# More one-hot row fetches per loop body in the GNN edge layer: six instead of four, with new step tables for SP, DVE, PE, ACT and Pool

A Trainium2 kernel in raw Bass, reviewed for correctness before it was run.

## The reference

~~~python
import numpy as np
import jax
import jax.numpy as jnp
def _softmax(x, axis=-1):
    return jax.nn.softmax(x, axis=axis)
def _gelu(x):
    return jax.nn.gelu(x, approximate=True)
def _silu(x):
    return jax.nn.silu(x)
def _sigmoid(x):
    return jax.nn.sigmoid(x)
def _layernorm(x, axis=-1, eps=1e-05):
    m = jnp.mean(x, axis=axis, keepdims=True)
    v = jnp.var(x, axis=axis, keepdims=True)
    return (x - m) / jnp.sqrt(v + eps)
def _scatter_add(tgt, idx, src, axis=0):
    return tgt.at[idx].add(src)
def _segment_sum(src, seg, n):
    return jax.ops.segment_sum(src, seg, n)
kernel_name = 'mk_gnn_preln_d1_gnn_r32_c5feb2'
def setup_inputs(seed: int=0):
    np.random.seed(seed)
    _w = jnp.asarray
    def _rec_inputs():
        import jax
        import jax.numpy as jnp
        _gk = jax.random.key(seed)
        x = -0.000202 + 1 * jax.random.normal(jax.random.fold_in(_gk, 1), (3125, 128), jnp.float32)
        src = jax.random.randint(jax.random.fold_in(_gk, 2), (50000,), 0, 3125, jnp.int32)
        dst = jax.random.randint(jax.random.fold_in(_gk, 3), (50000,), 0, 3125, jnp.int32)
        _o = jnp.argsort(dst, stable=True)
        src = src[_o]
        dst = dst[_o]
        edge_type_16 = jax.random.randint(jax.random.fold_in(_gk, 12), (50000,), 0, 16, jnp.int32)
        node_type_8 = jax.random.randint(jax.random.fold_in(_gk, 13), (3125,), 0, 8, jnp.int32)
        return (x, src, dst, edge_type_16, node_type_8)
    x, src, dst, edge_type_16, node_type_8 = _rec_inputs()
    def _L0_gnn_setup():
        import jax, jax.numpy as jnp
        import numpy as np
        N_NODES = 50000
        N_EDGES = 20000
        D = 128
        N_RELS = 16
        N_NTYPES = 8
        key = jax.random.key(seed)
        ks = jax.random.split(key, 9)
        return {'feats': jax.random.normal(ks[0], (N_NODES, D), dtype=jnp.float32), 'W_edge': jax.random.normal(ks[1], (N_RELS, D, D), dtype=jnp.float32) / np.sqrt(D), 'b_edge': jax.random.normal(ks[2], (N_RELS, D), dtype=jnp.float32) * 0.02, 'W_node': jax.random.normal(ks[3], (N_NTYPES, D, D), dtype=jnp.float32) / np.sqrt(D), 'b_node': jax.random.normal(ks[4], (N_NTYPES, D), dtype=jnp.float32) * 0.02, 'src': jax.random.randint(ks[5], (N_EDGES,), 0, N_NODES, dtype=jnp.int32), 'dst': jax.random.randint(ks[6], (N_EDGES,), 0, N_NODES, dtype=jnp.int32), 'ntypes': jax.random.randint(ks[7], (N_NODES,), 0, N_NTYPES, dtype=jnp.int32), 'etypes': jax.random.randint(ks[8], (N_EDGES,), 0, N_RELS, dtype=jnp.int32)}
    _L0_gnn_all = _L0_gnn_setup()
    _L0_gnn_in = {k: v for k, v in _L0_gnn_all.items() if k in ('W_edge', 'b_edge', 'W_node', 'b_node')}
    del _L0_gnn_all
    return {'x': x, 'src': src, 'dst': dst, 'edge_type_16': edge_type_16, 'node_type_8': node_type_8, 'L0_gnn_W_edge': _L0_gnn_in['W_edge'], 'L0_gnn_b_edge': _L0_gnn_in['b_edge'], 'L0_gnn_W_node': _L0_gnn_in['W_node'], 'L0_gnn_b_node': _L0_gnn_in['b_node']}
def reference(x, src, dst, edge_type_16, node_type_8, L0_gnn_W_edge, L0_gnn_b_edge, L0_gnn_W_node, L0_gnn_b_node):
    import jax
    import jax.numpy as jnp
    def _L0_gnn_ref(feats, W_edge, b_edge, W_node, b_node, src, dst, ntypes, etypes):
        import jax, jax.numpy as jnp
        import numpy as np
        N_NODES = 50000
        N_EDGES = 20000
        D = 128
        N_RELS = 16
        N_NTYPES = 8
        N, d = feats.shape
        T = W_edge.shape[0]
        hW = jnp.einsum('nd,tdf->tnf', feats, W_edge) + b_edge[:, None, :]
        msg = hW[etypes, src]
        seg = dst * T + etypes
        counts = jax.ops.segment_sum(jnp.ones(msg.shape[0], dtype=msg.dtype), seg, num_segments=N * T)
        msg = msg / counts[seg][:, None]
        agg = jax.ops.segment_sum(msg, dst, num_segments=N)
        hN = jnp.einsum('nd,tdf->tnf', feats, W_node) + b_node[:, None, :]
        out = hN[ntypes, jnp.arange(N)] + agg
        return jax.nn.relu(out)
    h = jnp.maximum(_layernorm(x, axis=-1), 0.0)
    x = x + _L0_gnn_ref(h, L0_gnn_W_edge, L0_gnn_b_edge, L0_gnn_W_node, L0_gnn_b_node, src, dst, node_type_8, edge_type_16)
    return x
_drawn_inputs = setup_inputs
def setup_inputs(seed=0):
    import zlib
    import numpy as np
    out = dict(_drawn_inputs(seed))
    spreads = {}
    factors = {'L0_gnn_b_node': 7.548}
    for name, (base, spread) in spreads.items():
        noise = np.random.default_rng([zlib.crc32(name.encode()), seed]).standard_normal(out[name].shape)
        drawn = base * np.exp(spread * noise) if base else spread * noise
        out[name] = jnp.asarray(drawn.astype(out[name].dtype))
    for name, factor in factors.items():
        out[name] = (out[name] * factor).astype(out[name].dtype)
    return out
~~~

## The kernel before

This version passed the check below.

Parts that the change does not touch are left out, as marked.

~~~python
import concourse.bass as bass
from concourse import mybir
from contextlib import ExitStack
F32, F16, I32 = mybir.dt.float32, mybir.dt.float16, mybir.dt.int32
ALU = mybir.AluOpType
ACT = mybir.ActivationFunctionType
AX = mybir.AxisListType
def gnn_layer(nc, x, src, dst, etype, ntype, w_edge, b_edge, w_node, b_node, out):
    N, D = x.shape
    E = src.shape[0]
    R = w_edge.shape[0]
    K = w_node.shape[0]
    P = 128
    NB = (N + P - 1) // P
    SEG = 8
    NLAST = N - (NB - 1) * P
    NT = (E + P - 1) // P
    NTF = E // P
    ELAST = E - NTF * P
    CH = (NT + P - 1) // P
    TC = CH * P
    PAIRS = (NT + 1) // 2
    W = 24
    W0 = 14
    RING = 4 * P
    PPB = 8
    LATE = 3
    BODY = 4 * PPB
    ITERS = (PAIRS - LATE) // BODY
    assert PAIRS - LATE - ITERS * BODY == 1 and NB == 4 * ITERS + 1 and R * W <= 512
    AHEAD = 128
    H_SCALE = 4096.0
    MID = NB * P // 2
    assert MID <= 2048
    FETCH_PARTS = ((0, 9), (9, 17), (17, NB))
    PADTYPE = 64
    PER = BODY + 2
    QUADS = (NT + 3) // 4
    WQ = 44
    CB = 7
    CA = 5
    CITERS = QUADS // (2 * CB)
    assert CITERS * 2 * CB == QUADS and 2 * QUADS == PAIRS and CB * WQ <= 512
    CN = NB * P + WQ
    RCW = NB * R * P // P
    h_table = nc.dram_tensor("h_table", (NB * P, 2 * D), F16, kind="Internal").ap()
    cnt_table = nc.dram_tensor("cnt_table", (NB, R, P), F32, kind="Internal").ap()
    rc_table = nc.dram_tensor("rc_table", (NB, R, P), F32, kind="Internal").ap()
    ctx = ExitStack()
    with ctx:
        def sb(name, shape, dt):
            return ctx.enter_context(nc.sbuf_tensor(name, shape, dt))
        def ps(name, shape, dt=F32):
            return ctx.enter_context(nc.psum_tensor(name, shape, dt))
        def sem(name):
            return ctx.enter_context(nc.semaphore(name))
        xs = sb("xs", [P, NB, D], F32)
        hh = sb("hh", [P, NB, 2 * D], F16)
        union_a = sb("union_a", [P, 2 * R * P], F32)
        hf = union_a[:, 0:NB * D].rearrange("p (b d) -> p b d", d=D)
        Sn = union_a[:, :].rearrange("p (q t n) -> p q t n", q=2, t=R)
        union_b = sb("union_b", [P, 2 * R * P], F32)
        MROWS = 3 * CH + 1
# ... lines 64 to 101 left out
        S = sb("S", [P, R, RING + W], F32)
        G = sb("G", [P, 2 * (BODY + LATE), 2 * D], F16)
# ... lines 104 to 172 left out
        issuing = sem("issuing")
        gathered = [sem(f"gathered{u}") for u in range(BODY)]
        gathered_p = [sem(f"gathered_p{u}") for u in range(LATE)]
        staged = sem("staged")
        oh_ready = sem("oh_ready")
# ... lines 178 to 187 left out
        os_free = sem("os_free")
        row_in = [sem("row_in0"), sem("row_in1")]
        row_used = sem("row_used")
        count_set = sem("count_set")
        fetch_oh = sem("fetch_oh")
        fetch_mm = sem("fetch_mm")
        fetched = sem("fetched")
        stored = [sem("stored0"), sem("stored1")]
        g_src = sem("g_src")
        g_rows = [sem(f"g_rows{k}") for k in range(4)]
        g_vec = sem("g_vec")
        g_oh = sem("g_oh")
        g_mm = sem("g_mm")
        g_blk = sem("g_blk")
        g_rc = sem("g_rc")
        g_rcst = sem("g_rcst")
        FLAG_MAX = 1 << 20
        def sp_load_rc(sp, b, p):
            sp.wait_ge(scaled, b + 1)
            sp.dma_start(rcb[:, p, :, :].rearrange("p t n -> p (t n)"),
                         rc_table[bass.ds(b, 1)].rearrange("o t n -> o (t n)").to_broadcast([P, R * P])
                         ).then_inc(rc_in[p], 16)
        def sp_load_row(sp, b, p):
            sp.wait_ge(row_used, b + 1)
            tile = 2 * (LATE + PPB * b + PPB - 1) + 1
            sp.dma_start(src_row[:, p, :],
                         src[bass.ds(tile * P, P)].rearrange("(o e) -> o e", o=1).to_broadcast([P, P])
                         ).then_inc(row_in[p], 16)
        def dve_fetch(dve, b, p, use, part):
            if part == 0:
                dve.wait_ge(row_in[p], (use + 1) * 16)
                nc.vector.tensor_scalar(src_r16[:, p, :], src_row[:, p, :], float(-MID), None,
                                        ALU.add).then_inc(row_used, 1)
                dve.wait_ge(fetch_mm, b + 1)
                dve.wait_ge(row_used, b + 3)
            first, end = FETCH_PARTS[part]
            nc.vector.tensor_tensor(fetch[:, first:end, :],
                                    src_r16[:, p:p + 1, :].to_broadcast([P, end - first, P]),
                                    node_of[:, first:end, :], ALU.is_equal).then_inc(fetch_oh, 1)
        def pe_fetch(pe, b, part):
            pe.wait_ge(fetch_oh, 3 * b + part + 1)
            if part == 0:
                pe.wait_ge(fetched, b + 1)
            for k in range(*FETCH_PARTS[part]):
                last = nc.tensor.matmul(misc[:, 0:2 * D], fetch[:, k, :], hh[:, k, :],
                                        start=(k == 0), stop=(k == NB - 1))
            if part == 2:
                last.then_inc(fetch_mm, 1)
        def act_fetch(act, b, g):
            act.wait_ge(fetch_mm, b + 2)
            nc.scalar.activation(G[:, 2 * (PPB * g + PPB - 1) + 1, :], misc[:, 0:2 * D],
                                 ACT.Copy).then_inc(fetched, 1)
        def sp_store(sp, b, p, use, rows=P):
            sp.wait_ge(fin, b + 3)
            sp.dma_start(out[bass.ds(b * P, rows), :], os_[0:rows, p, :]).then_inc(stored[p], 16)
            sp.wait_ge(stored[p], (use + 1) * 16)
            sp.sem_inc(os_free, 1)
        def act_node(act, b, p):
            act.wait_ge(node_mm, b + 1)
            for k in range(K):
                last = nc.scalar.activation(dg[:, p, k, :], id16[:, :], ACT.Copy,
                                            scale=wmask[:, bass.ds(b, 1), k])
            last.then_inc(dg_ready, 1)
        def act_node_out(act, b, p):
            act.wait_ge(node_mm, b + 3)
            act.wait_ge(out_mm, b + 1)
            nc.scalar.activation(bs[0:40, p, :], bsel[0:40, bass.ds(b * P, P)], ACT.Copy)
            nc.scalar.activation(hN[:, p, :, :], node_ps[:, :, :], ACT.Copy,
                                 scale=1.0 / H_SCALE).then_inc(hn_ready, 1)
        def act_zero(act, b, r):
            act.wait_ge(scaled, b + 3)
            nc.scalar.activation(S[:, :, r * P:(r + 1) * P], zeros3, ACT.Copy).then_inc(zeroed, 1)
        def pe_node(pe, b, p):
            pe.wait_ge(dg_ready, b + 1)
            pe.wait_ge(hn_ready, b + 1)
            for half in range(2):
                kk = slice(half * K // 2, (half + 1) * K // 2)
                for part in range(2):
                    last = nc.tensor.matmul(node_ps[:, kk, :],
                                            hh[:, bass.ds(b, 1), part * D:(part + 1) * D].rearrange("p o d -> p (o d)"),
                                            dg[:, p, kk, :], start=(part == 0), stop=(part == 1))
            last.then_inc(node_mm, 1)
        def pe_out_node(pe, b, p, into=None, rows=P):
            into = out_ps if into is None else into
            pe.wait_ge(hn_ready, b + 2)
            if into is out_ps:
                pe.wait_ge(fin, b + 2)
            for k in range(K):
                nc.tensor.matmul(into[0:rows, 0:D], hN[:, p, k, 0:rows], w_all[:, R + k, :],
                                 start=(k == 0), stop=False)
            nc.tensor.matmul(into[0:rows, 0:D], bs[0:40, p, 0:rows], bias[0:40, :], start=False, stop=False)
        def pe_out_edge(pe, b, p, half, into=None, rows=P):
            into = out_ps if into is None else into
# ... lines 281 to 285 left out
            if half == 1:
                last.then_inc(out_mm, 1)
        def pe_out(pe, b, p):
            pe_out_node(pe, b, p)
            pe_out_edge(pe, b, p, 0)
            pe_out_edge(pe, b, p, 1)
        def dve_scale(dve, b, p, r, use, rows=P):
            dve.wait_ge(rc_in[p], (use + 1) * 16)
            dve.wait_ge(out_mm, b + 1)
            if rows == P:
# ... lines 296 to 305 left out
        def windows(row, c0, n, engine):
# ... lines 307 to 313 left out
            return got
        def gather(pool, slot, index, done):
            nc.gpsimd.indirect_dma_start(
                out=G[:, slot, :], out_offset=None, in_=h_table[:, :],
                in_offset=bass.IndirectOffsetOnAxis(ap=index, axis=0)).then_inc(done, 16)
        block = ctx.enter_context(nc.Block())
        @block.sync
        def _(sp):
# ... lines 322 to 328 left out
            for k, c in enumerate((4, 0, 1, 2, 3)):
                sp.wait_ge(h_ready, k + 1)
                sp.dma_start(h_table[5 * c * P:5 * (c + 1) * P, :].rearrange("(b p) d -> p b d", p=P),
                             hh[:, 5 * c:5 * (c + 1), :]).then_inc(h_stored, 16)
            sp.dma_start(w_all[:, 0:R, :], w_edge.rearrange("t d f -> d t f")).then_inc(w_in, 16)
            sp.dma_start(w_all[:, R:R + K, :], w_node.rearrange("t d f -> d t f")).then_inc(w_in, 16)
            sp.wait_ge(consts, 2)
            sp.dma_start(bias[0:R, :], b_edge[:, :]).then_inc(w_in, 16)
            sp.dma_start(bias[32:32 + K, :], b_node[:, :]).then_inc(w_in, 16)
            sp.wait_ge(flag_ready, 1)
            bad = sp.value_load(flag[0:1, 0:1], min_val=0, max_val=FLAG_MAX)
            with sp.If(bad < 1):
                sp_load_row(sp, 0, 0)
                sp_load_row(sp, 1, 1)
                sp.wait_ge(cnt_ready, 1)
                sp.dma_start(cnt_table.rearrange("b t n -> t b n"),
                             cnt[:, 0:NB * P].rearrange("t (b n) -> t b n", n=P)).then_inc(cnt_moved, 16)
                sp.wait_ge(cnt_moved, 16)
                wide = "b t n -> (b t n)"
                sp.dma_start(rc_w, cnt_table.rearrange(wide).rearrange("(p c) -> p c", p=P)).then_inc(cnt_moved, 16)
                sp.wait_ge(rc_ready, 1)
                sp.dma_start(rc_table.rearrange(wide).rearrange("(p c) -> p c", p=P), rc_w).then_inc(rc_stored, 16)
                sp.wait_ge(rc_stored, 16)
                def body(i, first):
                    for g in range(4):
                        if not (first and g < 2):
                            sp_load_row(sp, 4 * i + g, g % 2)
                        sp_load_rc(sp, 4 * i + g, g % 2)
                        if not (first and g < 2):
                            sp_store(sp, 4 * i + g - 2, g % 2, 2 * i + g // 2 - 1)
                body(0, True)
                with sp.Fori(1, ITERS) as i:
                    body(i, False)
                sp_load_rc(sp, NB - 1, 0)
                for b in (NB - 3, NB - 2, NB - 1):
                    sp_store(sp, b, b % 2, b // 2, NLAST if b == NB - 1 else P)
            with sp.Else():
                def one(b, p, use, rows=P):
                    sp.wait_ge(g_rc, b + 1)
                    sp.dma_start(rc_table[bass.ds(b, 1)].rearrange("o t n -> (o t) n"),
                                 grc[:, :]).then_inc(g_rcst, 16)
                    sp.wait_ge(g_rcst, (b + 1) * 16)
                    sp_load_rc(sp, b, p)
                    sp_store(sp, b, p, use, rows)
                with sp.Fori(0, (NB - 1) // 2) as i:
                    one(2 * i, 0, i)
                    one(2 * i + 1, 1, i)
                one(NB - 1, 0, (NB - 1) // 2, NLAST)
            sp.wait_ge(stored[0], 16 * ((NB + 1) // 2))
            sp.wait_ge(stored[1], 16 * (NB // 2))
        @block.gpsimd
        def _(pool):
# ... lines 381 to 403 left out
            pool.wait_ge(h_stored, 16 * 5)
            for j in range(LATE):
                for a in range(2):
                    gather(pool, 2 * (BODY + j) + a, src_t[:, 2 * j + a:2 * j + a + 1], gathered_p[j])
            pool.wait_ge(flag_ready, 1)
            bad = pool.value_load(flag[0:1, 0:1], min_val=0, max_val=FLAG_MAX)
            pool.wait_ge(mask_ready, 1)
            with pool.If(bad < 1):
                def may_issue():
                    pool.sem_inc(issuing, 1)
                with pool.Fori(0, ITERS) as i:
                    for u in range(BODY):
                        if u % PPB == 0:
                            pool.wait_ge(pair_mm, LATE + BODY * i + u + PPB)
                        if u % (BODY // 2) == 0:
                            pool.wait_ge(staged, 2 * i + u // (BODY // 2) + 1)
                        if u % PPB == 0:
                            may_issue()
                        for a in range(1 if u % PPB == PPB - 1 else 2):
                            gather(pool, 2 * u + a, src_s[:, 2 * u + a:2 * u + a + 1], gathered[u])
                pool.wait_ge(pair_mm, LATE + BODY * ITERS + PPB)
                j = PAIRS - 1
                for a in range(2):
                    gather(pool, a, src_t[:, 2 * j + a:2 * j + a + 1], gathered[0])
            with pool.Else():
                for s in range(0, NB, SEG):
                    with pool.Fori(0, min(SEG, NB - s) * NT) as n:
                        pool.wait_ge(g_src, s * NT + n + 1)
                        pool.sem_inc(issuing, 1)
                        gather(pool, 0, src_s[:, 0:1], g_rows[s // SEG])
                        pool.wait_ge(g_rows[s // SEG], (n + 1) * 16)
        PARTS = [slice(0, 15), slice(15, NB)]
        @block.scalar
        def _(act):
            act.wait_ge(xpad_set, 1)
            nc.scalar.activation(vv[:, 1, :], vv[:, 1, :], ACT.Sqrt)
            row = 0
# ... lines 441 to 457 left out
            def relu(c):
                act.wait_ge(rstd_ready, 1 if c < 3 else 2)
                for b in range(5 * c, 5 * c + 5):
                    last = nc.scalar.activation(hf[:, b, :], xs[:, b, :], ACT.Relu, scale=rstd[:, b:b + 1],
                                                bias=nmr[:, b:b + 1])
                last.then_inc(relu_done, 1)
            def high(c):
                act.wait_ge(relu_done, c + 1)
                nc.scalar.activation(hh[:, 5 * c:5 * c + 5, 0:D], hf[:, 5 * c:5 * c + 5, :],
                                     ACT.Copy).then_inc(hi_done, 1)
            def std(part):
                act.wait_ge(var_ready, part + 1)
                nc.scalar.activation(vv[:, 2, PARTS[part]], vv[:, 0, PARTS[part]], ACT.Sqrt).then_inc(std_ready, 1)
            std(0)
            relu(0)
# ... lines 473 to 475 left out
            act.wait_ge(meta_tr, 2)
            nc.scalar.activation(dst_t[:, :], acc[1][:, :], ACT.Copy).then_inc(dst_out, 1)
            relu(3)
            high(2)
            high(3)
            nc.scalar.activation(src_t[:, :], acc[0][:, 0:TC], ACT.Copy).then_inc(src_ready, 1)
            act.wait_ge(meta_tr, 4)
            nc.scalar.activation(et_t[:, :], acc[2][:, :], ACT.Copy).then_inc(et_out, 1)
            nc.scalar.activation(et16[:, :], acc[2][:, 0:4 * QUADS], ACT.Copy).then_inc(et_out, 1)
            nc.scalar.activation(nt_t[:, :], misc[:, 0:NB], ACT.Copy).then_inc(et_out, 1)
            for s in (zeroed, hn_ready, fetched):
                act.sem_inc(s, 1)
# ... lines 488 to 490 left out
            nc.scalar.activation(count_of, iota_w[:, 0:WQ].unsqueeze(2).to_broadcast([P, WQ, 4 * CB]),
                                 ACT.Copy).then_inc(count_set, 1)
            for buf in cnt_q:
                nc.scalar.activation(buf, zcol[0:R, :].to_broadcast([R, CN]), ACT.Copy).then_inc(cnt_zeroed, 1)
            act.wait_ge(src_ready, 1)
            act.wait_ge(flag_ready, 1)
            bad = act.value_load(flag[0:1, 0:1], min_val=0, max_val=FLAG_MAX)
            with act.If(bad < 1):
                H = BODY // 2
                def stage(i, half):
                    c0 = 2 * LATE + 2 * BODY * i + 2 * H * half
                    nc.scalar.activation(src_s[:, 2 * H * half:2 * H * (half + 1)],
                                         src_t[:, bass.ds(c0, 2 * H)], ACT.Copy)
                    nc.scalar.activation(seg_s[:, 2 * H * half:2 * H * (half + 1)],
                                         seg[:, bass.ds(c0, 2 * H)], ACT.Copy).then_inc(staged, 1)
                act.wait_ge(seg_ready, 1)
                stage(0, 0)
                stage(0, 1)
                act.wait_ge(cnt_zeroed, 2)
                with act.Fori(0, CITERS) as i:
                    for q in range(2):
                        batch = 2 * i + q
                        at = windows(quad_i, batch * CB, CA, mybir.EngineType.Activation)
                        act.wait_ge(c_mm, batch + 2)
                        for v in range(CA):
                            last = nc.scalar.activation(cnt_q[(q + v) % 2][:, bass.ds(at[v], WQ)],
                                                        acc[2 + q][0:R, v * WQ:(v + 1) * WQ], ACT.Copy)
                        last.then_inc(c_out, 1)
                act.wait_ge(mask_ready, 1)
                act_node(act, 0, 0)
                nc.scalar.activation(node_of, node_col[:, :].unsqueeze(2).to_broadcast([P, NB, P]),
                                     ACT.Copy).then_inc(count_set, 1)
                act.wait_ge(ind_ready, 1)
                def body(i, first):
                    for g in range(4):
                        b = 4 * i + g
                        act_node_out(act, b, g % 2)
                        if not (first and g == 0):
                            act_zero(act, b - 1, (g - 1) % 4)
                        act_node(act, b + 1, (g + 1) % 2)
                        act_fetch(act, b, g)
                        if g % 2 == 1:
                            act.wait_ge(pair_mm, BODY + LATE + BODY * i + (g + 1) * PPB)
                            stage(i + 1, g // 2)
                body(0, True)
                with act.Fori(1, ITERS) as i:
                    body(i, False)
                act_node_out(act, NB - 1, 0)
            with act.Else():
                act.wait_ge(mask_ready, 1)
                def sweep(b):
                    with act.Fori(0, NT) as t:
                        n = b * NT + t
                        act.wait_ge(g_mm, n + 1)
                        nc.scalar.activation(src_s[:, 0:1], src_t[:, bass.ds(t, 1)],
                                             ACT.Copy).then_inc(g_src, 1)
                def one(b, p):
                    sweep(b)
                    act_node(act, b, p)
# ... lines 550 to 555 left out
                one(NB - 1, 0)
        @block.tensor
        def _(pe):
            pe.wait_ge(consts, 3)
            pe.wait_ge(meta_cast, 1)
            for a in range(3):
                for c in range(CH):
                    last = nc.tensor.transpose(acc[a][:, c * P:(c + 1) * P], meta_f[:, a * CH + c, :], id32[:, :])
                last.then_inc(meta_tr, 1)
            nc.tensor.transpose(misc[:, 0:P], meta_f[:, 3 * CH, :], id32[:, :]).then_inc(meta_tr, 1)
            pe.wait_ge(dst_out, 1)
            nc.tensor.matmul(acc[3][:, 0:TC // 2], ones[0:1, :], dst_t[0:1, 0:TC:2],
                             start=True, stop=True).then_inc(base_bc, 1)
            pe.wait_ge(viol_ready, 1)
# ... lines 570 to 582 left out
            with pe.If(bad < 1):
                def count(i, first):
                    for q in range(2):
                        pe.wait_ge(c_oh, 2 * i + q + 1)
                        if not first:
                            pe.wait_ge(c_out, 2 * i + q)
                            pe.wait_ge(c_out_v, 2 * i + q)
                        for v in range(CB):
                            for a in range(4):
                                bank = acc[2 + q] if v < CA else acc[q]
                                last = nc.tensor.matmul(bank[0:R, v * WQ:(v + 1) * WQ],
                                                        tcnt[:, q, :, 4 * v + a], ncnt[:, q, :, 4 * v + a],
                                                        start=(a == 0), stop=(a == 3))
                        last.then_inc(c_mm, 1)
                count(0, True)
                with pe.Fori(1, CITERS) as i:
                    count(i, False)
                pe.wait_ge(w_in, 64)
                def sums(pair, bank, g_slot, o, got, got_value, added):
                    pe.wait_ge(got, got_value)
                    pe.wait_ge(oh_ready, pair + 1)
                    if not (isinstance(added, int) and added == 0):
                        pe.wait_ge(s_add, added)
                    window = acc[bank][:, 0:R * W].rearrange("p (t n) -> p t n", n=W)
                    for a, w in ((1, W), (0, W0)):
                        for part in range(2):
                            last = nc.tensor.matmul(window[:, :, 0:w],
                                                    G[:, 2 * g_slot + a, part * D:(part + 1) * D],
                                                    oh[:, o, a, 0:R * w].rearrange("p (t n) -> p t n", n=w),
                                                    start=(a == 1 and part == 0), stop=(a == 0 and part == 1))
                    last.then_inc(pair_mm, 1)
                pe.wait_ge(c_out_v, 2 * CITERS + 1)
                for j in range(LATE):
                    if j == 2:
                        pe.wait_ge(c_out, 2 * CITERS + 1)
                    sums(j, j, BODY + j, (j - LATE) % 4, gathered_p[j], 32, 0)
                pe_node(pe, 0, 0)
                def body(i, first):
                    for u in range(BODY):
                        if u % PPB == PPB - 1:
                            pe.wait_ge(fetched, 4 * i + u // PPB + 2)
                        added = u if first else LATE + i * PER + (u - 3 if u >= 4 else u - 5)
                        sums(i * BODY + LATE + u, (u + LATE) % 4, u, u % 4, gathered[u],
                             16 * i + 16 if u % PPB == PPB - 1 else 32 * i + 32, added)
                        g, v = u // PPB, u % PPB
                        before = not (first and g == 0)
                        if v == 1 and before:
                            pe_out_node(pe, 4 * i + g - 1, (g - 1) % 2)
                        if v == 3 and before:
                            pe_out_edge(pe, 4 * i + g - 1, (g - 1) % 2, 0)
                        if v == 5 and before:
                            pe_out_edge(pe, 4 * i + g - 1, (g - 1) % 2, 1)
                        if v in (3, 4, 5):
                            pe_fetch(pe, 4 * i + g, v - 3)
                        if v == 6:
                            pe_node(pe, 4 * i + g + 1, (g + 1) % 2)
                body(0, True)
                with pe.Fori(1, ITERS) as i:
                    body(i, False)
                sums(PAIRS - 1, (PAIRS - 1) % 4, 0, 0, gathered[0], 32 * ITERS + 32,
                     LATE + (ITERS - 1) * PER + BODY - 3)
                pe_out_node(pe, NB - 2, 1)
                pe_out_node(pe, NB - 1, 0, misc, NLAST)
                for b, p, into, rows in ((NB - 2, 1, out_ps, P), (NB - 1, 0, misc, NLAST)):
                    for half in range(2):
                        pe_out_edge(pe, b, p, half, into, rows)
            with pe.Else():
                pe.wait_ge(w_in, 64)
                def tile(s, n, first, last_tile):
                    pe.wait_ge(g_rows[s // SEG], (n - s * NT + 1) * 16)
                    pe.wait_ge(g_oh, n + 1)
                    for q in range(4):
                        for part in range(2):
                            nc.tensor.matmul(acc[q][:, :], G[:, 0, part * D:(part + 1) * D],
                                             goh[:, q * 512:(q + 1) * 512],
                                             start=first and part == 0, stop=last_tile and part == 1)
                    nc.tensor.matmul(misc[0:R, 0:P], gt[:, :], gn[:, :],
                                     start=first, stop=last_tile).then_inc(g_mm, 1)
                def one(s, b, p):
                    pe.wait_ge(g_blk, b + 1)
                    tile(s, b * NT, True, False)
                    with pe.Fori(1, NT - 1) as t:
                        tile(s, b * NT + t, False, False)
                    tile(s, b * NT + NT - 1, False, True)
                    pe_node(pe, b, p)
                    pe_out(pe, b, p)
# ... lines 669 to 674 left out
        def _(dve):
# ... lines 676 to 683 left out
            for row, value in ((CH - 1, 0), (2 * CH - 1, N - 1), (3 * CH - 1, PADTYPE), (3 * CH, PADTYPE)):
                last = nc.vector.memset(meta_i[:, row, :], value)
            last.then_inc(xpad_set, 1)
            own(nc.vector.memset(nt_row[32:64, N:NB * P], PADTYPE))
            def chunk(c):
                dve.wait_ge(x_in[c], 32 if c == 4 else 16)
                for b in range(5 * c, 5 * c + 5):
                    own(nc.vector.bn_stats(stats[:, b, :], xs[:, b, :]))
                settle()
                for b in range(5 * c, 5 * c + 5):
                    own(nc.vector.bn_aggr(mv[:, b, :], stats[:, b, :]))
            def variance(part):
                settle()
                nc.vector.tensor_scalar(vv[:, 0, PARTS[part]], mv[:, PARTS[part], 1], 1e-5, None,
                                        ALU.add).then_inc(var_ready, 1)
            def inverse(part):
                bb = PARTS[part]
                var, r, t = (vv[:, k, bb] for k in range(3))
                dve.wait_ge(var_ready, part + 1)
                dve.wait_ge(std_ready, part + 1)
                own(nc.vector.reciprocal(r, t))
                settle()
# ... lines 706 to 777 left out
            dve.wait_ge(viol_sum, 1)
            nc.vector.tensor_copy(flag[:, :], misc[0:1, 256:257]).then_inc(flag_ready, 1)
            own(nc.vector.tensor_copy(base_i[:, :], dst_t[0:1, 0:TC:2]))
            own(nc.vector.tensor_copy(quad_i[:, :], dst_t[0:1, 0:4 * QUADS:4]))
# ... lines 782 to 808 left out
            with dve.If(bad < 1):
                DVE = mybir.EngineType.DVE
                def count_oh(batch, q):
                    c0 = batch * 4 * CB
                    for one_hots, column, n in ((tcnt, et16, R), (ncnt, relq, WQ)):
                        last = nc.vector.tensor_tensor(
                            one_hots[:, q, :, :],
                            column[:, bass.ds(c0, 4 * CB)].unsqueeze(1).to_broadcast([P, n, 4 * CB]),
                            count_of[:, 0:n, :], ALU.is_equal)
                    last.then_inc(c_oh, 1)
                def count_out(q, at):
                    for v in range(CA, CB):
                        last = nc.vector.tensor_copy(cnt_q[(q + v) % 2][:, bass.ds(at[v - CA], WQ)],
                                                     acc[q][0:R, v * WQ:(v + 1) * WQ])
                    last.then_inc(c_out_v, 1)
                dve.wait_ge(count_set, 1)
                dve.wait_ge(cnt_zeroed, 2)
# ... lines 826 to 838 left out
                def onehot(o, cols):
                    for a, width in ((0, R * W0), (1, R * W)):
                        last = nc.vector.tensor_scalar(oh[:, o, a, 0:width], iota_w[:, 0:width], cols[:, a:a + 1],
                                                       None, ALU.is_equal)
                    last.then_inc(oh_ready, 1)
                def add(pair, bank, at, adds):
                    dve.wait_ge(pair_mm, BODY + pair + 1)
                    dve.wait_ge(s_add, adds)
                    span = S[:, :, bass.ds(at, W)]
# ... lines 848 to 854 left out
                onehot(3, seg[:, 4:6])
                at = windows(ring_i, 0, LATE, DVE)
                dve.wait_ge(staged, 1)
                for j in range(LATE):
                    onehot(j, seg_s[:, 2 * j:2 * j + 2])
                    add(j, j, at[j], j)
# ... lines 861 to 868 left out
                dve.wait_ge(cnt_moved, 32)
                nc.vector.tensor_scalar(rc_w, rc_w, 1.0, H_SCALE, ALU.max, ALU.mult).then_inc(cvec, 1)
                dve.wait_ge(cvec, 1)
                nc.vector.reciprocal(rc_w, rc_w).then_inc(rc_ready, 1)
                def body(i, first):
                    n0 = LATE + i * PER
                    done = 0
                    for u in range(BODY):
                        pair = LATE + i * BODY + u
                        g, v = u // PPB, u % PPB
                        if u % 4 == 0:
                            at = windows(ring_i, LATE + i * BODY + u, 4, DVE)
                        if u == BODY // 2 - 3:
                            dve.wait_ge(staged, 2 * i + 2)
                        if u == BODY - 3:
                            dve.wait_ge(staged, 2 * i + 3)
                        w = (u + 3) % BODY
                        onehot(w % 4, seg_s[:, 2 * w:2 * w + 2])
                        if v < 3:
                            dve_fetch(dve, 4 * i + g, g % 2, 2 * i + g // 2, v)
                        add(pair, (u + LATE) % 4, at[u % 4], n0 + done)
                        done += 1
                        if u == BODY - 1:
                            dve.wait_ge(zeroed, 4 * i + g + 1)
                            dve.wait_ge(s_add, n0 + done)
                            nc.vector.tensor_tensor(S[:, :, 0:W], S[:, :, 0:W], S[:, :, RING:RING + W],
                                                    ALU.add).then_inc(s_add, 1)
                            done += 1
                            dve.wait_ge(s_add, n0 + done)
                            nc.vector.memset(S[:, :, RING:RING + W], 0.0).then_inc(s_add, 1)
                            done += 1
                        if v == PPB - 1:
                            dve.wait_ge(s_add, n0 + done)
                            dve_scale(dve, 4 * i + g, g % 2, g, 2 * i + g // 2)
                        if v == 6 and not (first and g == 0):
                            dve_finish(dve, 4 * i + g - 1, (g - 1) % 2)
                    assert done == PER
                body(0, True)
                with dve.Fori(1, ITERS) as i:
                    body(i, False)
                at = windows(ring_i, PAIRS - 1, 1, DVE)
                add(PAIRS - 1, (PAIRS - 1) % 4, at[0], LATE + ITERS * PER)
                dve.wait_ge(s_add, LATE + ITERS * PER + 1)
                dve_scale(dve, NB - 1, 0, 0, (NB - 1) // 2, NLAST)
                dve_finish(dve, NB - 2, 1)
                dve_finish(dve, NB - 1, 0, misc, NLAST)
            with dve.Else():
                nc.vector.memset(bbase[:, 0:1], 0.0).then_inc(g_vec, 1)
                GV = 6
                def tile(b, t):
                    n = b * NT + t
                    v0 = 1 + b + n * GV
# ... lines 921 to 939 left out
                    nc.vector.tensor_scalar(gt[:, :], iota_w[:, 0:R], et_t[:, bass.ds(t, 1)], None,
                                            ALU.is_equal).then_inc(g_oh, 1)
                def one(b, p, use):
                    with dve.Fori(0, NT) as t:
                        tile(b, t)
# ... lines 945 to 961 left out
_INS = ['x', 'src', 'dst', 'edge_type_16', 'node_type_8', 'L0_gnn_W_edge', 'L0_gnn_b_edge', 'L0_gnn_W_node',
        'L0_gnn_b_node']
def kernel(**inputs):
# ... lines 965 to 970 left out
    for name in _INS:
        a = _np.ascontiguousarray(inputs[name])
        arrays[f"in_{name}_dram"] = a
        args.append(nc.dram_tensor(f"in_{name}_dram", a.shape, _mybir.dt.from_np(a.dtype), kind="ExternalInput").ap())
    n, d = inputs['x'].shape
    args.append(nc.dram_tensor("out_0_dram", (n, d), _mybir.dt.float32, kind="ExternalOutput").ap())
# ... lines 977 to 980 left out
~~~

## The change

The fast path replaces some indirect gathers of `h_table` rows by an on-chip fetch: DVE builds one-hots from a row of source indices, PE multiplies them with `hh`, and ACT copies the result into `G`. The change raises the number of such fetches from four to six per body of 32 pairs, so Pool issues fewer gathers. A table `FETCHES` gives each fetch its DVE step, its PE step and the pair that consumes it. The helpers now take the body index `i` and the fetch index `k` in place of a block number.

~~~diff
--- before.py
+++ after.py
@@ -32,8 +32,13 @@
     H_SCALE = 4096.0
     MID = NB * P // 2
     assert MID <= 2048
     FETCH_PARTS = ((0, 9), (9, 17), (17, NB))
+    FETCHES = [(16 * h + v, 16 * h + t, 16 * h + u) for h in range(BODY // 16)
+               for v, t, u in ((0, 3, 7), (5, 8, 11), (10, 12, 15))]
+    NF = len(FETCHES)
+    assert NF % 2 == 0
+    FETCHED = [u for _, _, u in FETCHES]
     PADTYPE = 64
     PER = BODY + 2
     QUADS = (NT + 3) // 4
     WQ = 44
@@ -206,38 +211,39 @@
             sp.wait_ge(scaled, b + 1)
             sp.dma_start(rcb[:, p, :, :].rearrange("p t n -> p (t n)"),
                          rc_table[bass.ds(b, 1)].rearrange("o t n -> o (t n)").to_broadcast([P, R * P])
                          ).then_inc(rc_in[p], 16)
-        def sp_load_row(sp, b, p):
-            sp.wait_ge(row_used, b + 1)
-            tile = 2 * (LATE + PPB * b + PPB - 1) + 1
-            sp.dma_start(src_row[:, p, :],
+        def sp_load_row(sp, i, k):
+            sp.wait_ge(row_used, i * NF + k + 1)
+            tile = 2 * (LATE + BODY * i + FETCHED[k]) + 1
+            sp.dma_start(src_row[:, k % 2, :],
                          src[bass.ds(tile * P, P)].rearrange("(o e) -> o e", o=1).to_broadcast([P, P])
-                         ).then_inc(row_in[p], 16)
-        def dve_fetch(dve, b, p, use, part):
+                         ).then_inc(row_in[k % 2], 16)
+        def dve_fetch(dve, i, k, part):
+            f, p = i * NF + k, k % 2
             if part == 0:
-                dve.wait_ge(row_in[p], (use + 1) * 16)
+                dve.wait_ge(row_in[p], (i * (NF // 2) + k // 2 + 1) * 16)
                 nc.vector.tensor_scalar(src_r16[:, p, :], src_row[:, p, :], float(-MID), None,
                                         ALU.add).then_inc(row_used, 1)
-                dve.wait_ge(fetch_mm, b + 1)
-                dve.wait_ge(row_used, b + 3)
+                dve.wait_ge(fetch_mm, f + 1)
+                dve.wait_ge(row_used, f + 3)
             first, end = FETCH_PARTS[part]
             nc.vector.tensor_tensor(fetch[:, first:end, :],
                                     src_r16[:, p:p + 1, :].to_broadcast([P, end - first, P]),
                                     node_of[:, first:end, :], ALU.is_equal).then_inc(fetch_oh, 1)
-        def pe_fetch(pe, b, part):
-            pe.wait_ge(fetch_oh, 3 * b + part + 1)
+        def pe_fetch(pe, i, k, part):
+            f = i * NF + k
+            pe.wait_ge(fetch_oh, 3 * f + part + 1)
             if part == 0:
-                pe.wait_ge(fetched, b + 1)
-            for k in range(*FETCH_PARTS[part]):
-                last = nc.tensor.matmul(misc[:, 0:2 * D], fetch[:, k, :], hh[:, k, :],
-                                        start=(k == 0), stop=(k == NB - 1))
+                pe.wait_ge(fetched, f + 1)
+            for c in range(*FETCH_PARTS[part]):
+                last = nc.tensor.matmul(misc[:, 0:2 * D], fetch[:, c, :], hh[:, c, :],
+                                        start=(c == 0), stop=(c == NB - 1))
             if part == 2:
                 last.then_inc(fetch_mm, 1)
-        def act_fetch(act, b, g):
-            act.wait_ge(fetch_mm, b + 2)
-            nc.scalar.activation(G[:, 2 * (PPB * g + PPB - 1) + 1, :], misc[:, 0:2 * D],
-                                 ACT.Copy).then_inc(fetched, 1)
+        def act_fetch(act, i, k):
+            act.wait_ge(fetch_mm, i * NF + k + 2)
+            nc.scalar.activation(G[:, 2 * FETCHED[k] + 1, :], misc[:, 0:2 * D], ACT.Copy).then_inc(fetched, 1)
         def sp_store(sp, b, p, use, rows=P):
             sp.wait_ge(fin, b + 3)
             sp.dma_start(out[bass.ds(b * P, rows), :], os_[0:rows, p, :]).then_inc(stored[p], 16)
             sp.wait_ge(stored[p], (use + 1) * 16)
@@ -350,13 +356,18 @@
                 sp.dma_start(rc_table.rearrange(wide).rearrange("(p c) -> p c", p=P), rc_w).then_inc(rc_stored, 16)
                 sp.wait_ge(rc_stored, 16)
                 def body(i, first):
                     for g in range(4):
-                        if not (first and g < 2):
-                            sp_load_row(sp, 4 * i + g, g % 2)
+                        k = 3 * (g // 2)
+                        if g % 2 == 0 and not (first and g == 0):
+                            sp_load_row(sp, i, k)
                         sp_load_rc(sp, 4 * i + g, g % 2)
+                        if g % 2 == 1:
+                            sp_load_row(sp, i, k + 2)
                         if not (first and g < 2):
                             sp_store(sp, 4 * i + g - 2, g % 2, 2 * i + g // 2 - 1)
+                        if g % 2 == 0 and not (first and g == 0):
+                            sp_load_row(sp, i, k + 1)
                 body(0, True)
                 with sp.Fori(1, ITERS) as i:
                     body(i, False)
                 sp_load_rc(sp, NB - 1, 0)
@@ -418,9 +429,9 @@
                         if u % (BODY // 2) == 0:
                             pool.wait_ge(staged, 2 * i + u // (BODY // 2) + 1)
                         if u % PPB == 0:
                             may_issue()
-                        for a in range(1 if u % PPB == PPB - 1 else 2):
+                        for a in range(1 if u in FETCHED else 2):
                             gather(pool, 2 * u + a, src_s[:, 2 * u + a:2 * u + a + 1], gathered[u])
                 pool.wait_ge(pair_mm, LATE + BODY * ITERS + PPB)
                 j = PAIRS - 1
                 for a in range(2):
@@ -524,12 +535,15 @@
                 def body(i, first):
                     for g in range(4):
                         b = 4 * i + g
                         act_node_out(act, b, g % 2)
+                        k = 3 * (g // 2)
+                        if g % 2 == 1:
+                            act_fetch(act, i, k + 1)
                         if not (first and g == 0):
                             act_zero(act, b - 1, (g - 1) % 4)
                         act_node(act, b + 1, (g + 1) % 2)
-                        act_fetch(act, b, g)
+                        act_fetch(act, i, k if g % 2 == 0 else k + 2)
                         if g % 2 == 1:
                             act.wait_ge(pair_mm, BODY + LATE + BODY * i + (g + 1) * PPB)
                             stage(i + 1, g // 2)
                 body(0, True)
@@ -618,23 +632,24 @@
                     sums(j, j, BODY + j, (j - LATE) % 4, gathered_p[j], 32, 0)
                 pe_node(pe, 0, 0)
                 def body(i, first):
                     for u in range(BODY):
-                        if u % PPB == PPB - 1:
-                            pe.wait_ge(fetched, 4 * i + u // PPB + 2)
+                        if u in FETCHED:
+                            pe.wait_ge(fetched, NF * i + FETCHED.index(u) + 2)
                         added = u if first else LATE + i * PER + (u - 3 if u >= 4 else u - 5)
                         sums(i * BODY + LATE + u, (u + LATE) % 4, u, u % 4, gathered[u],
-                             16 * i + 16 if u % PPB == PPB - 1 else 32 * i + 32, added)
+                             16 * i + 16 if u in FETCHED else 32 * i + 32, added)
                         g, v = u // PPB, u % PPB
                         before = not (first and g == 0)
                         if v == 1 and before:
                             pe_out_node(pe, 4 * i + g - 1, (g - 1) % 2)
                         if v == 3 and before:
                             pe_out_edge(pe, 4 * i + g - 1, (g - 1) % 2, 0)
                         if v == 5 and before:
                             pe_out_edge(pe, 4 * i + g - 1, (g - 1) % 2, 1)
-                        if v in (3, 4, 5):
-                            pe_fetch(pe, 4 * i + g, v - 3)
+                        for k, (_, t, _) in enumerate(FETCHES):
+                            if 0 <= u - t < 3:
+                                pe_fetch(pe, i, k, u - t)
                         if v == 6:
                             pe_node(pe, 4 * i + g + 1, (g + 1) % 2)
                 body(0, True)
                 with pe.Fori(1, ITERS) as i:
@@ -883,10 +898,11 @@
                         if u == BODY - 3:
                             dve.wait_ge(staged, 2 * i + 3)
                         w = (u + 3) % BODY
                         onehot(w % 4, seg_s[:, 2 * w:2 * w + 2])
-                        if v < 3:
-                            dve_fetch(dve, 4 * i + g, g % 2, 2 * i + g // 2, v)
+                        for k, (t, _, _) in enumerate(FETCHES):
+                            if 0 <= u - t < 3:
+                                dve_fetch(dve, i, k, u - t)
                         add(pair, (u + LATE) % 4, at[u % 4], n0 + done)
                         done += 1
                         if u == BODY - 1:
                             dve.wait_ge(zeroed, 4 * i + g + 1)
~~~

## The check

The check is the build for the chip, then a run in the instruction-level simulator with its race detector on. The run must end, and the outputs must be finite and agree with the reference within bounds. The ways it can end:

A. it passes
B. a data race: two accesses to the same memory (SBUF, PSUM or DRAM) that nothing orders, a PSUM bank conflict among them
C. a semaphore race: a wait that different increments can meet, or an increment or clear that is not ordered with a wait and can change what the wait sees
D. deadlock or hang: instructions wait on each other for ever, whether the build finds the cycle, the simulator stops, or the run times out
E. NaN or inf turns up in an output or on the way
F. wrong values: finite, but they differ from the reference by more than the check allows
G. a read of memory that was never written or still holds another tile's data, or an access out of bounds
H. the build refuses the kernel: no space, an operand or instruction that the hardware rules do not allow, or a check of the builder such as low-precision accumulation
I. the chip stops the program with an error

## The review, before the run

**Constants.** N=3125 and E=50000 give NB=25, NT=391, PAIRS=196, BODY=32, ITERS=6. `FETCHED` is [7, 11, 15, 23, 27, 31] and NF=6. The fetch number is f = 6i + k. NF is even, so f % 2 equals `k % 2`.

**Counts in the helpers.**
- `fetch_oh`: three increments per fetch against `3 * f + part + 1`. Safe.
- `fetch_mm` and `fetched`: the offsets are unchanged, with f in place of b. PE waits `NF * i + FETCHED.index(u) + 2`, which is the copy of that same fetch. Safe.
- `row_in[p]`: fetch f is use f // 2, written `i * (NF // 2) + k // 2 + 1`. Safe.
- `gathered[u]`: Pool's `1 if u in FETCHED else 2` matches PE's 16 or 32 per trip. The closing `gathered[0]` wait of `32 * ITERS + 32` holds because 0 is not in `FETCHED`.

**Buffers.**
- `fetch` and `misc` are single buffers. DVE waits `fetch_mm >= f + 1` and PE waits `fetched >= f + 1`, so neither is overwritten early.
- `G[:, 2 * FETCHED[k] + 1, :]` is written by ACT after the matmul of fetch f. That matmul follows the previous trip's `sums(u)` in PE order. Safe.
- `S`: in each group `act_zero` still precedes the fetch that PE awaits at u = 7, 15, 23 and 31. Adds after those steps therefore remain ordered behind the zeroing.

**Steady-state order.**
- DVE starts fetches at u = 0, 5, 10, 16, 21, 26, and PE runs them at 3, 8, 12, 19, 24, 28.
- DVE at u=5 waits for PE's u=5, which needs from DVE only the one-hot and fetch part from u=2 and the add from u=1. There is no cycle.
- ACT's `act_fetch(k + 1)` follows `act_node_out(4i+1)`, which needs PE's u=6. PE wants the result at u=11. Safe.
- On SP, row k=2 needs DVE u=0, row 3 needs u=5, row 4 needs u=10 and row 5 needs u=16. The stores between them need finishes at u=6 and 14, and the store after row 5 needs the finish at u=22. No cycle inside the body.

**SP prologue: the place that deserves the least trust.** `sp_load_row` changed from `(sp, b, p)` to `(sp, i, k)`. The two calls before the loop are outside every hunk and still read
`sp_load_row(sp, 0, 0)` and `sp_load_row(sp, 1, 1)`.

In the old form the second call meant block 1, buffer 1. In the new form it means body 1, fetch 1. The new body skips k=0 and k=1 on the first trip, so the prologue should load (0, 0) and (0, 1).

For (1, 1) the wait `sp.wait_ge(row_used, i * NF + k + 1)` asks for 1·6 + 1 + 1 = 8. The old call asked for 2.

`row_used` must start at 2. `dve_fetch` waits for f + 3 after its own increment, and the load of row f must follow the conversion of row f − 2. Reaching 8 therefore takes six DVE conversions.

Those conversions are inside DVE's body, which comes after `dve.wait_ge(cnt_moved, 32)`. Both increments of `cnt_moved` come from DMAs that SP issues after the stuck call. SP waits for DVE's conversions while DVE waits for SP's count DMAs. `row_used` stays at 2.

The other engines then stop behind these two. PE gets no `fetch_oh`, ACT gets no `fetch_mm`, and Pool stops on `pair_mm`.

Even without the `cnt_moved` wait, fetch 1 would lack its row. Had SP passed, buffer 1 would hold tile 2·(3+32+11)+1 = 93 instead of 29.

The only escape is the `Else` path, taken when `flag` is nonzero. The inputs are sorted random destinations, for which the fast path was built, so `bad` should be 0.

**Numerics, shapes, build.** The operand shapes and dtypes are those of the version that passed. The row slice for tile 93 lies inside `src`, and the loop expressions stay affine.

Chances: A 3%, B 1%, C 1%, D 92%, E 0%, F 1%, G 1%, H 1%, I 0%.

Forecast: D

## The result

The version deadlocked.

~~~text
DeadlockException: Deadlock detected!
simulate(): machine quiescent with 8 timeline(s) still parked — deadlock:
  core 0 I-1835: parked on SemWait { wait: SyncWait { sync_type: semaphore, id: 178, ant_name: Some("oh_ready"), wait_mode: sem_ge_imm, wait_value: Some(7), wait_reg: None }, receive_overhead_ns: 12 }
  core 0 I-4323: parked on SemWait { wait: SyncWait { sync_type: semaphore, id: 120, ant_name: Some("cnt_moved"), wait_mode: sem_ge_imm, wait_value: Some(32), wait_reg: None }, receive_overhead_ns: 7 }
  core 0 I-4325: parked on DeviceAcquire { device: Engine { engine: DVE, component: WAIT_STAGE }, role: OTHER, parts: DeviceParts { mask: 65535, mode: 0 } }
  core 0 I-4330: parked on DeviceAcquire { device: Engine { engine: DVE, component: WAIT_STAGE }, role: OTHER, parts: DeviceParts { mask: 65535, mode: 0 } }
  core 0 I-5819: parked on SemWait { wait: SyncWait { sync_type: semaphore, id: 179, ant_name: Some("pair_mm"), wait_mode: sem_ge_reg, wait_value: None, wait_reg: Some("Pool_tmp_452") }, receive_overhead_ns: 8 }
  core 0 I-89: parked on SemWait { wait: SyncWait { sync_type: semaphore, id: 193, ant_name: Some("row_used"), wait_mode: sem_ge_imm, wait_value: Some(8), wait_reg: None }, receive_overhead_ns: 0 }
  core 0 I-959: parked on SemWait { wait: SyncWait { sync_type: semaphore, id: 196, ant_name: Some("fetch_mm"), wait_mode: sem_ge_imm, wait_value: Some(2), wait_reg: None }, receive_overhead_ns: 8 }
  core 0 I-961: parked on DeviceAcquire { device: Engine { engine: Activation, component: WAIT_STAGE }, role: OTHER, parts: DeviceParts { mask: 65535, mode: 0 } }
  Core 0: DVE waits for SP, SP waits for DVE.
  The program has branches, so an instruction said to be still to come may never run.
  Core 0: DVE is stuck at I-4323 (TensorScalarPtr, kernel.py:885): cnt_moved (Sem120) is 0 and must be >= 32. SP I-91 (DMACopy, kernel.py:350) would add 16, but comes 1 instruction after I-89, where SP is stuck; 1 more instruction would add to it.
  Core 0: SP is stuck at I-89 (DMACopy, kernel.py:218): row_used (Sem193) is 2 and must be >= 8. DVE I-4338 (TensorScalarPtr, kernel.py:225) would add 1, but comes 5 instructions after I-4323, where DVE is stuck; 11 more instructions would add to it.
  Core 0: PL is stuck at I-5819 (FusedRegOps, just before kernel.py:322): pair_mm (Sem179) is 38 and must be >= 43. PE I-1839 (Matmult, kernel.py:623) would add 1, but comes 4 instructions after I-1835, where PE is stuck; 61 more instructions would add to it.
[cut]
~~~

## The repair

A later version passed the same check. Against the failing version:

~~~diff
--- before.py
+++ after.py
@@ -339,19 +339,19 @@
             sp.dma_start(w_all[:, 0:R, :], w_edge.rearrange("t d f -> d t f")).then_inc(w_in, 16)
             sp.dma_start(w_all[:, R:R + K, :], w_node.rearrange("t d f -> d t f")).then_inc(w_in, 16)
             sp.wait_ge(consts, 2)
             sp.dma_start(bias[0:R, :], b_edge[:, :]).then_inc(w_in, 16)
             sp.dma_start(bias[32:32 + K, :], b_node[:, :]).then_inc(w_in, 16)
             sp.wait_ge(flag_ready, 1)
             bad = sp.value_load(flag[0:1, 0:1], min_val=0, max_val=FLAG_MAX)
             with sp.If(bad < 1):
                 sp_load_row(sp, 0, 0)
-                sp_load_row(sp, 1, 1)
+                sp_load_row(sp, 0, 1)
                 sp.wait_ge(cnt_ready, 1)
                 sp.dma_start(cnt_table.rearrange("b t n -> t b n"),
                              cnt[:, 0:NB * P].rearrange("t (b n) -> t b n", n=P)).then_inc(cnt_moved, 16)
                 sp.wait_ge(cnt_moved, 16)
                 wide = "b t n -> (b t n)"
                 sp.dma_start(rc_w, cnt_table.rearrange(wide).rearrange("(p c) -> p c", p=P)).then_inc(cnt_moved, 16)
                 sp.wait_ge(rc_ready, 1)
                 sp.dma_start(rc_table.rearrange(wide).rearrange("(p c) -> p c", p=P), rc_w).then_inc(rc_stored, 16)
                 sp.wait_ge(rc_stored, 16)
~~~

## Why

**Cause.** The patch gave `sp_load_row` a new meaning. It was `def sp_load_row(sp, b, p):` with block and buffer, and became `def sp_load_row(sp, i, k):` with body trip and fetch index. The calls inside SP's `body` were rewritten, but the two calls ahead of it were not:

`sp_load_row(sp, 0, 0)`
`sp_load_row(sp, 1, 1)`

The new first body skips k=0 and k=1, so the prologue has to load fetches (0, 0) and (0, 1). The stale second call asks for fetch 1 of body 1.

**Arithmetic.** The wait is `sp.wait_ge(row_used, i * NF + k + 1)`. With NF = 6, (0, 0) needs 1 and (1, 1) needs 6 + 1 + 1 = 8. The old call needed b + 1 = 2. The tool shows `row_used` at 2 with 8 required, as an immediate. In `body(0, True)` the required value is at most 6, and in the `Fori` it depends on the loop variable. Only the stale call yields the constant 8.

**Code order.** On SP, the stuck load comes before both DMAs that add 16 to `cnt_moved`: the store to `cnt_table` and the reload into `rc_w`. On DVE, `dve.wait_ge(cnt_moved, 32)` comes before `body(0, True)`. The instructions that raise `row_used` further are the conversions in `dve_fetch`, inside that body.

SP therefore waits for six conversions that lie behind DVE's wait, and DVE waits for 32 counts that lie behind SP's wait. The tool reports the same pair: SP at I-89 with `row_used` 2, and DVE at I-4323 with `cnt_moved` 0.

**The others follow.**
- PE is parked on `oh_ready` ≥ 7. This is `sums` for pair 6, which is u=3 of the first body. Its one-hot is built at u=0 of DVE's body.
- `pair_mm` is 38. DVE's waits use `BODY + pair + 1`, so 38 means pairs 0 to 5 are done.
- Pool needs 43 = 3 + 32·1 + 0 + 8, which is trip i=1, u=0.
- ACT needs `fetch_mm` ≥ 2, which is `act_fetch(act, 0, 0)`.

**Repair.** One argument changes: `sp_load_row(sp, 0, 1)`. Its wait becomes 0 + 1 + 1 = 2, a value that `row_used` had reached in the failing run, so SP goes on to the count DMAs. Its tile becomes 2·(3 + 0 + 11) + 1 = 29, the row of fetch 1, whose result PE uses at u=11. The stale call would have read tile 2·(3 + 32 + 11) + 1 = 93.

The repair cures the fault and does not merely silence the check. The early wait now asks for a count that is reached without DVE's loop, and the right row goes into buffer 1. No other line differs from the failing version, and that version passed. The fetch table, the helpers and the rewritten loop bodies therefore needed no correction to pass.

**A half measure would not do (not run).** Moving the stale call below the count DMAs would leave fetch 1 without a row. DVE would wait at `row_in[1]` ≥ 16 while SP waited for conversions after it.

**Not settled.** The report as printed does not say what the queued entries on the DVE and Activation wait stages (I-4325, I-4330, I-961) are. Nothing shown tells whether six fetches run faster than four.

## On a chip

The fault would hang a chip too: by the code, on the fast path neither SP's wait for 8 nor DVE's wait for 32 can be met, whatever the timing. The Trainium skill's page "Debugging Trainium Hangs" names an unsatisfiable set of semaphore waits as a cause of kernel hangs. No chip run is shown.

## The review in hindsight

The review was right in both letter and cause. The deciding step was to look for callers of the changed helper outside the hunks, and to put the old arguments into the new formula: `sp_load_row(sp, 1, 1)` gives 8 where the old call gave 2. It then placed SP's count DMAs after that call and DVE's conversions after `dve.wait_ge(cnt_moved, 32)`, which closes the cycle. The predicted standing value, "`row_used` stays at 2", is the one the tool printed.

One secondary statement was imprecise. The review said "PE gets no `fetch_oh`", but PE stops earlier, on `oh_ready` ≥ 7. At u=3 the call to `sums` precedes `pe_fetch`, and the one-hot for pair 6 is made only at u=0 of DVE's body. Reading PE's loop in order would have shown this. It does not alter the forecast.

## What to carry to other kernels

When a helper's parameters change meaning but keep their number and type, list every call, including prologue and epilogue calls outside the diff, and evaluate its wait with the new formula. Check that the prologue issues exactly the items that the first loop trip skips. A wait placed before a loop whose value needs work done inside that loop deserves a trace on the producer's engine, to see what that engine itself waits for first.
